# A change to a kernel

A Trainium2 kernel in raw Bass. Each change is traced through the code before it is run; then its result is given, and at the end why.

## The kernel

This version passes the check below. Parts that the changes do not touch are left out, as marked.

~~~python
from contextlib import ExitStack
import concourse.bass as bass
from concourse import mybir
F32 = mybir.dt.float32
BF16 = mybir.dt.bfloat16
I32 = mybir.dt.int32
ALU = mybir.AluOpType
ACT = mybir.ActivationFunctionType
AX_X = mybir.AxisListType.X
ds = bass.ds
P = 128
N = 6250
D = 128
E = 100000
# ... lines 15 to 17 left out
FC = FF // P
EA = 16
HALF = E // 2
EPS = 1e-5
BIG = 1e30
NT = 125
TILES = N // NT
GRP = 5
GROUPS = TILES // GRP
assert TILES * NT == N and GROUPS * GRP == TILES
AW = DH + 1
RW = H * AW
QKV = 3 * D
W = P
G = 14
CH = G * P
NW = N + W
# ... lines 35 to 38 left out
RING = 4
TE = 112
# ... lines 41 to 46 left out
BLK = -(-HALF // CH)
NB = 2 * BLK
# ... lines 49 to 52 left out
ITERS1 = -(-(NB + N // W - RING) // RING)
assert RING * ITERS1 + RING + 4 <= TE <= P
EG = 7
KE = EG * EA
KR = KE - EA
EN = EG * D
NE = G // EG
# ... lines 60 to 66 stand in the diff
        def dram(name, shape, dt):
            return nc.dram_tensor(name, shape, dt, kind="Internal").ap()
        def sb(name, shape, dt=F32):
# ... lines 70 to 85 stand in the diff
        ident = sb("ident", [P, P])
        iota_row = sb("iota_row", [P, P])
        iota_col = sb("iota_col", [P, 1])
        ones = sb("ones", [P, P])
# ... lines 90 to 103 left out
        eps_ln = sb("eps_ln", [P, 1])
        tab_sb = [sb(f"tab_sb{l}", [1, 5 * TE], I32) for l in range(2)]
        iters_sb = sb("iters_sb", [1, 4], I32)
        nj = [sb(f"nj{l}", [P, TE]) for l in range(2)]
        njc = sb("njc", [P, TE])
        ucol = sb("ucol", [P, TE])
        way_sb = sb("way_sb", [P, 2 * TE])
# ... lines 111 to 114 left out
        top = [0]
        def carve(n, start=None):
            if start is not None:
                top[0] = start
            a = arena[:, top[0]:top[0] + n]
            top[0] += n
            assert top[0] <= ARENA, top[0]
            return a
# ... lines 123 to 128 left out
        idx = carve(RING * G).bitcast(I32)
# ... lines 130 to 148 left out
        small = top[0]
        hot0 = RING * G * 2 * D + 2 * G * RW
        wqkv = carve(QKV, hot0)
        w1r = carve(2 * D)[0:EA]
        reql = carve(KE + 1)[0:EA]
        b1row = carve(2 * D)[0:1]
# ... lines 155 to 165 stand in the diff
        dstf = carve(2 * EQ)
# ... lines 167 to 172 stand in the diff
        nch = carve(NB)
        cum = carve(NB)
        spos = carve(NB)
# ... lines 176 to 181 stand in the diff
        h1 = carve(GRP * D)
        h1c = carve(2 * GRP * D)
# ... lines 184 to 198 left out
        outT = carve(W)
        fout = carve(2 * D)
        norm3 = [carve(n) for n in (6, 2, 1, 1)]
        acc1 = carve(2 * NW, max(middle, top[0]))
        deg = carve(NW)
        ps = ctx.enter_context(nc.psum_tensor("ps", [P, 8 * 512], F32))
        def bank(b, n=1):
# ... lines 206 to 222 stand in the diff
        l_qw = [sem(f"l_qw{k}") for k in range(2)]
# ... lines 224 to 248 left out
        block = ctx.enter_context(nc.Block())
# ... lines 250 to 256 stand in the diff
        by_tile = lambda i: nodes[:, 0:N].rearrange("f (p t) -> f t p", t=TILES)[:, ds(i * GRP, GRP), :]
# ... lines 258 to 285 left out
            def link(ins, apart=False):
                ins.then_inc(s_, 1)
                eng.reg_add(made, made, 1)
                if apart:
                    eng.wait_ge(s_, 1)
                eng.wait_ge(s_, made)
            return link
        @block.sync
# ... lines 294 to 312 stand in the diff
                sp.dma_start(v3(idx, RING)[:, r, :], by_lane(i0[ds(off, CH)])).then_inc(l_ix[r], 16)
            def load_heads(chunk, r):
                off = entry0(chunk, 0, NB * CH)
                sp.dma_start(v3(dcol, RING)[:, r, 0:G], by_lane(d0[ds(off, CH)])).then_inc(l_ld[r], 16)
                sp.dma_start(v3(dcol, RING)[:, r, G:DC], by_lane(d0[ds(off + G, CH)])[:, 0:2]).then_inc(l_ld[r], 16)
            def load_line(chunk):
                off = entry0(chunk, 0, NB * CH)
                sp.dma_start(dstb, d0[ds(off, DB)].rearrange("(a n) -> a n", a=1).to_broadcast([P, DB])).then_inc(l_db, 16)
# ... lines 321 to 330 stand in the diff
            bases(sp, (l_dcr, 0), (l_hT, 0))
# ... lines 332 to 367 left out
            row = lambda t: t.rearrange("(a n) -> a n", a=1)
# ... lines 369 to 385 stand in the diff
                    for k, t in enumerate((ln1g, ln1b)):
                        sp.dma_start(ln1_cols[:, k:k + 1], t.rearrange("(p a) -> p a", a=1)).then_inc(s_w4, 16)
                if c == 2:
# ... lines 389 to 391 left out
                    for h in range(2):
                        sp.dma_start(ea1[h * BASE1:h * BASE1 + HALF, :].rearrange("(p c) f -> p (c f)", p=EP),
                                     ea[h * HALF:(h + 1) * HALF, :].rearrange("(p c) f -> p (c f)", p=EP)).then_inc(s_eac, 16)
                if c in (2, 3):
                    w = (w1f, w1b)[c - 2]
                    sp.wait_ge(s_blk, 3)
                    for t in range(EG - 1):
# ... lines 399 to 405 stand in the diff
            for c in range(2):
# ... lines 407 to 411 left out
            for r in range(RING):
                sp.wait_ge(s_init, 3)
                sp.wait_ge(l_ix[r], all_i)
                sp.wait_ge(l_ld[r], all_d if r < 2 else all_f)
            sp.wait_ge(s_init, 3)
            sp.wait_ge(l_db, all_l)
            sp.wait_ge(l_qw[0], all_d)
            sp.wait_ge(l_qw[1], all_e)
# ... lines 420 to 426 stand in the diff
                sp.dma_start(eat_s[:, r, :], ea1[ds(off, CH), :].rearrange("(p g) f -> p (g f)", g=G)).then_inc(m_at[r], 16)
                sp.dma_start(v3(idx1, RING)[:, r, :], i1[ds(off, CH)].rearrange("(p g) -> p g", g=G)).then_inc(m_ix[r], 16)
                sp.dma_start(v3(dcol1, RING)[:, r, :], d1[ds(off, CH)].rearrange("(p g) -> p g", g=G)).then_inc(m_ld[r], 16)
# ... lines 430 to 432 left out
            with sp.Fori(0, GROUPS) as i:
                sp.wait_ge(n_ys, i + 2)
                sp.dma_start(y_tab.rearrange("(p t w) d -> p t (w d)", t=TILES, w=2)[:, ds(i * GRP, GRP), :],
                             v3(yst[:, ds((i % 2) * (GRP * 2 * D), GRP * 2 * D)], GRP)[0:NT, :, :]).then_inc(n_yo, 16)
# ... lines 437 to 443 stand in the diff
            loaded = counter(sp, "loaded", 16)
# ... lines 445 to 447 left out
            def sp_msgs(r, new, a_, b_, c_):
# ... lines 449 to 456 left out
                if c_ is not None:
                    base = sp.value_load(tab_sb[1][0:1, ds(5 * c_ + 1, 1)], min_val=0, max_val=N - W)
# ... lines 459 to 472 left out
        def _(pool):
            g = nc.gpsimd
            g.memset(ident[:, :], 0.0).then_inc(s_const, 1)
            g.memset(ones[:, :], 1.0).then_inc(s_const, 1)
            pool.wait_ge(s_const, 2)
            g.affine_select(out=ident[:, :], in_=ident[:, :], compare_op=ALU.not_equal, fill=1.0, base=0,
# ... lines 479 to 500 stand in the diff
            pool.wait_ge(s_pre, 1)
            pool.dma_start(d0[1:1 + E].rearrange("(h p c) -> p h c", h=2, c=EQ), v3(dstf, 2)[0:EP]).then_inc(s_d0, 16)
            pool.dma_start(one(d1[HALF:BASE1]), fill[0:1, 0:gap]).then_inc(s_ea, 16)
            pool.dma_start(one(d1[END1:ALL1]), fill[0:1, 0:tail]).then_inc(s_ea, 16)
# ... lines 505 to 516 stand in the diff
                pool.dma_start(b1row[:, k * D:(k + 1) * D], row(b)).then_inc(s_w2, 16)
            for k, w in enumerate((w2f, w2b, wu)):
                pool.dma_start(w2wu[:, k * D:(k + 1) * D], w).then_inc(s_w2, 16)
            pool.dma_start(epsc[:, :], row(eps).to_broadcast([P, 1])).then_inc(s_w2, 16)
# ... lines 521 to 529 stand in the diff
                           fill[4:20, 0:gap * EA // 16]).then_inc(s_ea, 16)
            pool.dma_start(ea1[END1:ALL1, :].rearrange("(p a) f -> p (a f)", p=16),
# ... lines 532 to 561 stand in the diff
            landed = counter(pool, "landed", 16)
            asked = counter(pool, "pool_asked", BASE)
            turned_ = counter(pool, "pool_turned", BASE - 1)
            n0 = pool.value_load(iters_sb[0:1, 0:1], min_val=1, max_val=ITERS0)
            kv_s = kv.rearrange("p (u g d) -> p u g d", u=RING, g=G)
            def gather_chunk(r):
                pool.wait_ge(s_init, 3)
                pool.wait_ge(l_ix[r], landed)
# ... lines 570 to 593 left out
            def pool_pass(new, mid, old, out_):
                if new is not None:
                    x3 = v3(xs[:, ds(new * (GRP * D), GRP * D)], GRP)
# ... lines 597 to 607 left out
                if old is not None:
                    pool.wait_ge(n_xT, old + 1)
                    g.tensor_copy(by_tile(old), v3(nTx, GRP)[:, :, 0:NT]).then_inc(n_x1c, 1)
            g.tensor_tensor(rows[:, 1:2, :], rows[:, 1:2, :], rows[:, 2:3, :], ALU.add).then_inc(m_pool, 1)
# ... lines 612 to 615 left out
            pool.wait_ge(n_yo, 16 * GROUPS)
# ... lines 617 to 623 stand in the diff
                pool.wait_ge(m_buf, 4)
# ... lines 625 to 638 left out
            g.memset(mark[:, 1:2], 0.0)
# ... lines 640 to 672 stand in the diff
            first_loads()
            act.wait_ge(s_wmm, 1)
            a.activation(w2u[:, 0:2 * D], bank(0)[:, 0:2 * D], ACT.Copy).then_inc(s_wcp, 1)
            act.wait_ge(s_wmm, 2)
            a.activation(w1blk[KR:KE + 1, :].rearrange("p (k g d) -> p k g d", k=2, g=EG),
                         bank(1)[KR:KE + 1, 0:2 * D].rearrange("p (k d) -> p k d", k=2)[:, :, None, :].to_broadcast([KE + 1 - KR, 2, EG, D]),
                         ACT.Copy).then_inc(s_wcp, 1)
            act.wait_ge(s_wcp, 2)
            for k, w in enumerate((w1f, w1b)):
                act.dma_start(w1blk[KR:KE, (k + 1) * EN - D:(k + 1) * EN], w[D:D + EA, :]).then_inc(s_w3, 16)
            act.wait_ge(s_wmm, 3)
# ... lines 684 to 690 stand in the diff
            plus1 = counter(act, "act_plus1", BASE + 1)
# ... lines 692 to 712 left out
            def penalties(u, r):
# ... lines 714 to 716 left out
                a.activation(v3(penl, RING)[:, r, 0:HW].rearrange("p (h g) -> p h g", h=H)[:, :, 1:G],
                             steps[:, None, 1:G].to_broadcast([P, H, G - 1]), ACT.Copy, scale=-BIG).then_inc(l_penl, 1)
                act.reg_add(plus1, plus1, 1)
            def act_edges(r, new, a_, b_, c_, e_):
                u = r % 2
                if b_ is not None:
                    a.activation(v3(dcr, 2)[:, u, :], v3(dcol, RING)[:, (r + 2) % RING, 1:G + 1], ACT.Identity,
                                 bias=nj[0][:, ds(b_, 1)]).then_inc(l_dcr, 1)
                if c_ is not None:
                    a.activation(uc[:, 1 - u:2 - u], ucol[:, ds(c_, 1)], ACT.Copy)
# ... lines 727 to 733 stand in the diff
                    if a_ is not None:
# ... lines 735 to 760 left out
            def normalised(to, t3, norm):
                for t in range(GRP):
                    last = a.activation(to[:, t, :], t3[:, t, :], ACT.Identity, scale=norm[3][:, t:t + 1], bias=norm[4][:, t:t + 1])
# ... lines 764 to 805 left out
            passes3(act, act_pass)
# ... lines 807 to 813 stand in the diff
            older = counter(act, "act_older", BASE - 2)
# ... lines 815 to 863 left out
        def _(pe):
# ... lines 865 to 891 stand in the diff
                last = tp(bank(0)[:, k * D:(k + 1) * D], w2wu[:, k * D:(k + 1) * D], ident[:, :])
            last.then_inc(s_wmm, 1)
            for k in range(2):
                mm(bank(1)[0:KE + 1, k * D:(k + 1) * D], reql[:, :], w1r[:, k * D:(k + 1) * D], start=True, stop=False)
                last = mm(bank(1)[0:KE + 1, k * D:(k + 1) * D], reql_one[:, :], b1row[:, k * D:(k + 1) * D], start=False, stop=True)
            last.then_inc(s_wmm, 1)
# ... lines 898 to 917 left out
            def queries(u, k, again):
# ... lines 919 to 926 left out
                for t in range(n):
                    last = mm(bank(k)[:, t * D:(t + 1) * D], hotT_s[:, u, s0 + t, :], v3(qwin, 2)[:, u, :])
# ... lines 929 to 989 left out
            def pe_pass(new, mid, old, out_):
# ... lines 991 to 1012 left out
                if mid is not None:
# ... lines 1014 to 1024 left out
                    for t in range(GRP):
                        if t == GRP - 2 and old is not None:
                            turn_rows(new, old, out_)
                        for c in range(FC):
                            if t == 0:
                                pe.wait_ge(n_f1s, mid * FC + (c + 1))
                            last = mm(bank(2, 2)[:, t * D:(t + 1) * D], v3(ffT, FC)[:, c, t * P:(t + 1) * P], fc2_sb[:, c, :],
# ... lines 1032 to 1042 left out
            for c in range(FC):
                last = mm(bank(4)[:, c:c + 1], fc1_sb[:, c * P:(c + 1) * P], ln1_cols[:, 1:2])
            last.then_inc(n_b1, 1)
            pe.sem_inc(n_xTp, 1)
            passes3(pe, pe_pass)
            pe.wait_ge(n_ys, GROUPS + 1)
# ... lines 1049 to 1055 stand in the diff
            now = counter(pe, "pe_now", BASE + 1)
            prev = counter(pe, "pe_prev", BASE - 1)
# ... lines 1058 to 1065 left out
            def attr_T(r):
                pe.wait_ge(m_at[r], landed_)
                for k in range(NE):
                    last = tp(bank(4)[0:KE, k * P:(k + 1) * P], eat_s[:, r, k * KE:(k + 1) * KE], ident[:, :])
# ... lines 1070 to 1074 left out
            def pe_msgs(r, new, a_, b_, c_):
                u = r % 2
                w = 1 - u
                if new is not None:
# ... lines 1079 to 1082 left out
                    for k, (s0, n) in enumerate(PIECES):
                        pe.wait_ge(m_con, piece_)
                        for t in range(s0, s0 + n):
                            last = mm(bank(6 + u)[:, 0:W], yg_s[:, r, t, :], hot1_s[:, u, t, :], start=(t == 0), stop=(t == G - 1))
# ... lines 1087 to 1092 left out
                if a_ is not None:
                    base = pe.value_load(tab_sb[1][0:1, ds(5 * a_ + 1, 1)], min_val=0, max_val=N - W)
# ... lines 1095 to 1123 left out
        @block.vector
        def _(dve):
# ... lines 1126 to 1149 stand in the diff
                link(ts(nch[:, 0:nv], nch[:, 0:nv], 1.0 / W, -0.5 * (W - 1) / W, ALU.mult, ALU.add))
                v.tensor_copy(spos[:, 0:nv], first[:, 0:nv])
                link(ts(nch[:, 0:nv], nch[:, 0:nv], MAGIC, None, ALU.add))
                link(ts(nch[:, 0:nv], nch[:, 0:nv], -MAGIC, 1.0, ALU.add, ALU.add))
                link(v.tensor_tensor_scan(cum[:, 0:nv], ones[:, 0:nv], nch[:, 0:nv], 0.0, op0=ALU.mult, op1=ALU.add))
                step = float(W)
# ... lines 1156 to 1163 left out
                which, below, off, tile, way = (c(n) for n in range(5))
# ... lines 1165 to 1174 left out
                entry = tbe[0:rows_, 0:5].bitcast(I32)
                if l:
                    link(ts(way, which, float(BLK), None, ALU.is_ge))
                    ts(entry[:, 0:1], which, float(CH), None, ALU.mult)
                    ts(entry[:, 1:2], off, float(N - W), None, ALU.min)
                    v.scalar_tensor_tensor(entry[:, 2:3], way, float(NW), off, ALU.mult, ALU.add)
                    v.tensor_copy(entry[:, 4:5], off)
                    ts(entry[:, 3:4], way, float(EN), None, ALU.mult)
                    ts(tbe[0:rows_, 5:6], off, -1.0, None, ALU.mult)
# ... lines 1184 to 1214 stand in the diff
            ts(w2u[:, 2 * D:3 * D], w2wu[:, 2 * D:3 * D], epsc[:, :], None, ALU.mult).then_inc(s_wq, 1)
            dve.wait_ge(s_wq, 3)
            dve.wait_ge(s_init, 3)
            n0 = dve.value_load(iters_sb[0:1, 0:1], min_val=1, max_val=ITERS0)
# ... lines 1219 to 1349 left out
            def normalise(to, t3, norm):
                link(v.reciprocal(norm[3], norm[2]))
                for t in range(GRP):
                    last = ts(to[:, t, :], t3[:, t, :], norm[1][:, 2 * t:2 * t + 1], norm[3][:, t:t + 1], ALU.subtract, ALU.mult)
# ... lines 1354 to 1359 left out
            def dve_pass(new, mid, old, out_):
# ... lines 1361 to 1377 left out
                if new is not None:
# ... lines 1379 to 1383 left out
                    tt(r3, xg(new), v3(bank(0, 2)[:, 0:GRP * D], GRP), ALU.add).then_inc(n_res, 1)
                    dve.wait_ge(n_res, new + 1)
# ... lines 1386 to 1392 stand in the diff
            dve.wait_ge(n_y, GROUPS)
            dve.wait_ge(n_x1c, GROUPS + 1)
# ... lines 1395 to 1401 stand in the diff
            dve.reg_mov(now, BASE + 1)
# ... lines 1403 to 1416 left out
            def hidden_rows(u, j):
# ... lines 1418 to 1420 left out
                rows_ = yg_s[:, u, s0:s0 + n, :]
                tt(rows_, v3(bank(j)[:, 0:n * D], n), rows_, ALU.add).then_inc(m_hid, 1)
                dve.reg_add(block_, block_, 1)
            def dve_msgs(r, new, a_, b_, c_):
# ... lines 1425 to 1436 left out
                if b_ is not None:
                    base = dve.value_load(tab_sb[1][0:1, ds(5 * b_ + 1, 1)], min_val=0, max_val=N - W)
# ... lines 1439 to 1485 left out
~~~

## The check

Each version is built for the chip and then run in the instruction-level simulator with its race detector on. The run must end, and the outputs must be finite and agree with the reference within bounds. A version can fail by a data race, a semaphore race, a deadlock, NaN or inf, wrong values, a read of memory that it has not written, or a refusal by the build. The simulator fills memory that was never written with NaN and refuses most reads of bytes that still belong to an earlier tile. The race detector takes semaphore waits and drains, with what follows from them, as order. Queue order serves between TensorE's matmuls and transposes, except in the row-tile case below; on another engine it does not order a compute instruction's write after an earlier compute instruction's read, whatever the distance. It also counts as data races, when nothing orders them, two engines on one PSUM bank and 32-partition quadrant, reads included; two matmuls from different row tiles of one tiling mode into one bank and quadrant; and two Pool instructions in which different Q7 cores both read or both write the same 16 partitions, the cores being counted from each operand's start partition. A wait on an engine's compute instruction covers its earlier compute instructions. Most reads of SBUF or PSUM bytes last written under another tensor's name are refused, padding included.

## Change 1, to the kernel above

~~~diff
--- before.py
+++ after.py
@@ -60,7 +60,15 @@
 MAGIC = 1.5 * 2 ** 23
 FAR = 1e5
 BASE = 8
-EP, EQ = 125, 400
+EP, EQ = 80, 625
+PT, PG = 49, 7
+PGROUPS = PT // PG
+PN = P * PT
+FULL = N // PT
+LAST = N - FULL * PT
+assert PT == PG * PGROUPS and FULL == P - 1
+WHOLE = 112
+TAB = PN + W
 def gnn_kernel(nc, x, src, dst, ea, wq, wk, wv, w0, ln1g, ln1b, fc1w, fc1b, fc2w, fc2b, ln2g, ln2b,
                req, w1f, b1f, w2f, b2f, w1b, b1b, w2b, b2b, wu, bu, eps, out):
     with ExitStack() as ctx:
@@ -70,16 +78,15 @@
             return ctx.enter_context(nc.sbuf_tensor(name, shape, dt))
         def sem(name):
             return ctx.enter_context(nc.semaphore(name))
-        kvq_tab = dram("kvq_tab", (NW, QKV), F32)
+        kvq_tab = dram("kvq_tab", (TAB, QKV), F32)
         y_tab = dram("y_tab", (2 * N, D), F32)
         d0 = dram("d0", (ALL0 + DC,), F32)
         i0 = dram("i0", (ALL0,), I32)
         d1 = dram("d1", (ALL1,), F32)
         i1 = dram("i1", (ALL1,), I32)
         ea1 = dram("ea1", (ALL1, EA), F32)
-        firsts = [dram(f"first{l}", (NB,), F32) for l in range(2)]
-        tabs = [dram(f"tab{l}", (TE, 5), I32) for l in range(2)]
-        negs = [dram(f"neg{l}", (TE,), F32) for l in range(2)]
+        tab1 = dram("tab1", (TE, 5), I32)
+        neg1 = dram("neg1", (TE,), F32)
         ways = dram("ways", (TE, 2), F32)
         xs = sb("xs", [P, TILES * D])
         nodes = sb("nodes", [P, NW])
@@ -155,11 +162,11 @@
         reql_one = carve(KE + 1)[0:1]
         w2wu = carve(4 * D)
         assert top[0] <= hot0 + 2 * CH
-        xT = carve(2 * GRP * P, 0)
-        KVR = 5
-        BY_POOL = (2, 4, 6, 8)
-        slots = [(0, 0), (1, 0), (3, 0), (2, 0), (4, 0), (0, 1), (3, 1), (1, 1), (4, 1), (2, 1)]
-        kvst = carve(KVR * GRP * QKV)
+        xT = carve(2 * PG * P, 0)
+        KVR = 3
+        slots = [(i % KVR, i // KVR) for i in range(PGROUPS)]
+        uses = [len(range(k, PGROUPS, KVR)) for k in range(KVR)]
+        kvst = carve(KVR * PG * QKV)
         srci = carve(2 * EQ).bitcast(I32)
         srcb = carve(2 * EQ).bitcast(I32)
         dsti = carve(2 * EQ).bitcast(I32)
@@ -167,6 +174,7 @@
         FW = 2304
         assert FW >= ALL0 + DC - 1 - E and FW >= BASE1 - HALF
         fill = carve(FW)
+        assert top[0] <= hot0
         carve(0, small)
         iota_r = carve(64)
         first = carve(NB + 2)
@@ -176,6 +184,10 @@
         hotv = carve(64)
         col = carve(8)
         tbe = carve(16)
+        marki = carve(2 * NB).bitcast(I32)[0:1]
+        markf = carve(2 * NB)[0:1]
+        diag = carve(TE)
+        markb = carve(2 * NB)
         nTa = carve(GRP * NT, 0)
         nTh = carve(GRP * P)
         res = carve(GRP * D)
@@ -206,17 +218,16 @@
             return ps[:, b * 512:(b + n) * 512]
         s_const = sem("s_const"); s_pool = sem("s_pool")
         s_w = sem("s_w"); s_w2 = sem("s_w2"); s_w3 = sem("s_w3"); s_w4 = sem("s_w4"); s_blk = sem("s_blk"); s_dst = sem("s_dst")
-        s_x = [sem(f"s_x{k}") for k in range(GROUPS // 2)]
-        s_xr = sem("s_xr")
+        s_x = [sem(f"s_x{k}") for k in range(4)]
+        s_xb = [sem(f"s_xb{k}") for k in range(2)]; s_xz = sem("s_xz"); s_xr = sem("s_xr")
         s_wmm = sem("s_wmm"); s_wcp = sem("s_wcp")
         s_xTp = sem("s_xTp"); s_xT = sem("s_xT"); s_kv = sem("s_kv")
-        s_ca = sem("s_ca"); s_cv = sem("s_cv"); s_kvo = [sem(f"s_kvo{k}") for k in range(5)]
+        s_ca = sem("s_ca"); s_cv = sem("s_cv"); s_kvo = [sem(f"s_kvo{k}") for k in range(KVR)]
         s_pre = sem("s_pre"); s_d0 = sem("s_d0"); s_arr = sem("s_arr"); s_ea = sem("s_ea"); s_eac = sem("s_eac")
-        s_first = [sem(f"s_first{l}") for l in range(2)]
-        s_tab = sem("s_tab"); s_tabo = [sem(f"s_tabo{l}") for l in range(2)]
-        s_tabi = [sem(f"s_tabi{l}") for l in range(2)]
-        s_dv = sem("s_dv"); s_wq = sem("s_wq"); s_init = sem("s_init");
-        s_njc = sem("s_njc")
+        s_mark = sem("s_mark"); s_markf = sem("s_markf"); s_markb = sem("s_markb")
+        s_tab = sem("s_tab"); s_turn = sem("s_turn"); s_tab0 = sem("s_tab0")
+        s_tabo = sem("s_tabo"); s_tabi = sem("s_tabi")
+        s_dv = sem("s_dv"); s_wq = sem("s_wq"); s_init = sem("s_init")
         l_ix = [sem(f"l_ix{k}") for k in range(RING)]
         l_ld = [sem(f"l_ld{k}") for k in range(RING)]
         l_db = sem("l_db")
@@ -250,7 +261,7 @@
         dst_halves = dst.rearrange("(h p c) -> p h c", h=2, c=EQ)
         src_halves = src.rearrange("(h p c) -> p h c", h=2, c=EQ)
         v3 = lambda a, b: a.rearrange("p (b c) -> p b c", b=b)
-        by_row = lambda t, a, n: t[0:N, :].rearrange("(p t) d -> p t d", t=TILES)[:, a:a + n, :]
+        by_row = lambda t, a, n: t[0:PN, :].rearrange("(p t) d -> p t d", t=PT)[:, a:a + n, :]
         one = lambda a: a.rearrange("(a n) -> a n", a=1)
         acts = lambda j: j // 2 + 1
         vecs = lambda j: (j + 1) // 2
@@ -294,19 +305,24 @@
         def _(sp):
             for k, w in enumerate((wk, wv, wq)):
                 sp.dma_start(wqkv[:, k * D:(k + 1) * D], w).then_inc(s_w, 16)
-            x_rows = x.rearrange("(p t) d -> p t d", t=TILES)
-            span = 2 * GRP
-            for k in range(GROUPS // 2):
-                sp.dma_start(v3(xs[:, :], TILES)[0:NT, k * span:(k + 1) * span, :], x_rows[:, k * span:(k + 1) * span, :]).then_inc(s_x[k], 16)
-                if k == 0:
-                    sp.dma_start(v3(xs[:, :], TILES)[NT:P, :, :], x_rows[0:P - NT, :, :]).then_inc(s_xr, 16)
-            kvst_s = kvst.rearrange("p (u t d) -> p u t d", u=KVR, t=GRP)
+            x3 = v3(xs[:, 0:PT * D], PT)
+            x_rows = x[0:FULL * PT, :].rearrange("(p t) d -> p t d", t=PT)
+            sp.dma_start(x3[0:WHOLE, 0:PG, :], x_rows[0:WHOLE, 0:PG, :]).then_inc(s_x[0], 16)
+            sp.dma_start(x3[WHOLE:FULL, 0:PG, :], x_rows[WHOLE:FULL, 0:PG, :]).then_inc(s_xb[0], 16)
+            sp.dma_start(x3[FULL:P, 0:LAST, :], x[FULL * PT:N, :].rearrange("(p t) d -> p t d", p=1)).then_inc(s_xb[0], 16)
+            sp.wait_ge(s_xz, 1)
+            sp.dma_start(x3[0:WHOLE, PG:3 * PG, :], x_rows[0:WHOLE, PG:3 * PG, :]).then_inc(s_x[1], 16)
+            sp.dma_start(x3[WHOLE:FULL, PG:PT, :], x_rows[WHOLE:FULL, PG:PT, :]).then_inc(s_xb[1], 16)
+            for k in (2, 3):
+                sp.dma_start(x3[0:WHOLE, (2 * k - 1) * PG:(2 * k + 1) * PG, :],
+                             x_rows[0:WHOLE, (2 * k - 1) * PG:(2 * k + 1) * PG, :]).then_inc(s_x[k], 16)
+            kvst_s = kvst.rearrange("p (u t d) -> p u t d", u=KVR, t=PG)
             def store_rows(i):
                 u = slots[i][0]
-                sp.wait_ge(s_ca, acts(i * GRP + GRP - 1))
-                sp.wait_ge(s_cv, vecs(i * GRP + GRP - 1))
-                sp.dma_start(by_row(kvq_tab, i * GRP, GRP)[:, :, 0:QKV], kvst_s[0:NT, u, :, :]).then_inc(s_kvo[u], 16)
-            entry0 = lambda chunk, f, top_: sp.value_load(tab_sb[0][0:1, ds(5 * chunk + f, 1)], min_val=0, max_val=top_)
+                sp.wait_ge(s_ca, acts(i * PG + PG - 1))
+                sp.wait_ge(s_cv, vecs(i * PG + PG - 1))
+                sp.dma_start(by_row(kvq_tab, i * PG, PG), kvst_s[:, u, :, :]).then_inc(s_kvo[u], 16)
+            entry0 = lambda chunk, f, top_: sp.value_load(tab_sb[0][0:1, ds(chunk + f * TE, 1)], min_val=0, max_val=top_)
             by_lane = lambda a: a.rearrange("(p g) -> p g", g=G)
             def load_index(chunk, r):
                 off = entry0(chunk, 0, NB * CH)
@@ -321,10 +337,9 @@
             def load_queries(chunk, u):
                 base = entry0(chunk, 1, N)
                 sp.dma_start(v3(qwin, 2)[:, u, :], kvq_tab[ds(base, W), 2 * D:QKV]).then_inc(l_qw[u], 16)
-            for i in range(GROUPS):
-                if i not in BY_POOL:
-                    store_rows(i)
-            sp.wait_ge(s_tabi[0], 32)
+            for i in range(PGROUPS):
+                store_rows(i)
+            sp.wait_ge(s_tab0, 2)
             sp.wait_ge(s_arr, 16 * 3)
             sp.wait_ge(s_d0, 48)
             n0 = sp.value_load(iters_sb[0:1, 0:1], min_val=1, max_val=ITERS0)
@@ -369,17 +384,20 @@
             def late_loads(c):
                 if c == 0:
                     sp.wait_ge(s_tab, 2)
-                    sp.dma_start(tabs[1], tbe[0:TE, 0:5].bitcast(I32)).then_inc(s_tabo[1], 16)
-                    sp.dma_start(negs[1].rearrange("(p c) -> p c", c=1), tbe[0:TE, 5:6]).then_inc(s_tabo[1], 16)
-                    sp.dma_start(ways, tbe[0:TE, 7:9]).then_inc(s_tabo[1], 16)
+                    sp.dma_start(tab1, tbe[0:TE, 0:5].bitcast(I32)).then_inc(s_tabo, 16)
+                    sp.dma_start(neg1.rearrange("(p c) -> p c", c=1), tbe[0:TE, 5:6]).then_inc(s_tabo, 16)
+                    sp.dma_start(ways, tbe[0:TE, 7:9]).then_inc(s_tabo, 16)
+                    node_rows = x.rearrange("(p t) d -> p t d", t=TILES)
+                    sp.dma_start(v3(xs[:, :], TILES)[0:NT, :, :], node_rows).then_inc(s_xr, 16)
+                    sp.dma_start(v3(xs[:, :], TILES)[NT:P, :, :], node_rows[0:P - NT, :, :]).then_inc(s_xr, 16)
                     sp.dma_start(w0_sb[:, :], w0).then_inc(s_w4, 16)
                     sp.dma_start(fc1_sb[:, :], fc1w).then_inc(s_w4, 16)
                     sp.dma_start(fc2_sb[:, :, :], fc2w.rearrange("(c p) d -> p c d", p=P)).then_inc(s_w4, 16)
                 if c == 1:
-                    sp.wait_ge(s_tabo[1], 48)
-                    sp.dma_start(tab_sb[1][:, :], tabs[1].rearrange("(a e) f -> a (e f)", a=1)).then_inc(s_tabi[1], 16)
-                    sp.dma_start(nj[1][:, :], negs[1].rearrange("(a e) -> a e", a=1).to_broadcast([P, TE])).then_inc(s_tabi[1], 16)
-                    sp.dma_start(way_sb[:, :], ways.rearrange("(a e) f -> a (e f)", a=1).to_broadcast([P, 2 * TE])).then_inc(s_tabi[1], 16)
+                    sp.wait_ge(s_tabo, 48)
+                    sp.dma_start(tab_sb[1][:, :], tab1.rearrange("(a e) f -> a (e f)", a=1)).then_inc(s_tabi, 16)
+                    sp.dma_start(nj[1][:, :], neg1.rearrange("(a e) -> a e", a=1).to_broadcast([P, TE])).then_inc(s_tabi, 16)
+                    sp.dma_start(way_sb[:, :], ways.rearrange("(a e) f -> a (e f)", a=1).to_broadcast([P, 2 * TE])).then_inc(s_tabi, 16)
                     for k, t in enumerate((ln1g, ln1b, fc2b, ln2g, ln2b)):
                         sp.dma_start(rows[:, k, :], row(t).to_broadcast([P, D])).then_inc(s_w4, 16)
                     sp.dma_start(fc1b_sb[:, :], fc1b.rearrange("(c p) -> p c", p=P), allow_slow_non_contiguous=True).then_inc(s_w4, 16)
@@ -399,7 +417,7 @@
                         sp.dma_start(w1blk[t * EA:(t + 1) * EA, (c - 2) * EN + t * D:(c - 2) * EN + (t + 1) * D],
                                      w[D:D + EA, :]).then_inc(s_w4, 16)
             for k in range(KVR):
-                sp.wait_ge(s_kvo[k], 32)
+                sp.wait_ge(s_kvo[k], 16 * uses[k])
             sp.sem_inc(s_init, 1)
             for c in range(2):
                 load_queries(c, c)
@@ -420,7 +438,7 @@
             sp.sem_inc(l_over, 1)
             sp.wait_ge(l_over, 4)
             sp.wait_ge(s_eac, 32)
-            sp.wait_ge(s_tabi[1], 48)
+            sp.wait_ge(s_tabi, 48)
             eat_s = v3(eat, RING)
             def load_chunk(chunk, r):
                 off = sp.value_load(tab_sb[1][0:1, ds(5 * chunk, 1)], min_val=0, max_val=NB * CH)
@@ -437,7 +455,7 @@
                 sp.wait_ge(n_yo, 16 * i + 16)
                 sp.sem_inc(n_yfree, 1)
             sp.wait_ge(s_eac, 32)
-            sp.wait_ge(s_tabi[1], 48)
+            sp.wait_ge(s_tabi, 48)
             sp.wait_ge(m_buf, 4)
             n1 = sp.value_load(iters_sb[0:1, 1:2], min_val=1, max_val=ITERS1)
             spent = counter(sp, "spent", BASE + NP_)
@@ -479,22 +497,15 @@
                             pattern=[[-1, P]], channel_multiplier=1).then_inc(s_const, 1)
             g.iota(iota_row[:, :], [[1, P]], base=0, channel_multiplier=0, allow_small_or_imprecise_dtypes=True).then_inc(s_const, 1)
             g.iota(iota_col[:, :], [[0, 1]], base=0, channel_multiplier=1, allow_small_or_imprecise_dtypes=True).then_inc(s_const, 1)
+            g.iota(iota_r, [[RING, 64]], base=0, channel_multiplier=0, allow_small_or_imprecise_dtypes=True).then_inc(s_const, 1)
             g.memset(fill, 0.0).then_inc(s_pool, 1)
             pool.wait_ge(s_pool, 1)
             g.affine_select(out=fill, in_=fill, compare_op=ALU.not_equal, fill=FAR, base=-1,
                             pattern=[[0, FW]], channel_multiplier=1).then_inc(s_pool, 1)
             pool.wait_ge(s_pool, 2)
             g.memset(fill[0:1, :], -1.0).then_inc(s_pool, 1)
-            g.iota(iota_r, [[RING, 64]], base=0, channel_multiplier=0, allow_small_or_imprecise_dtypes=True).then_inc(s_pool, 1)
-            kvst_s = kvst.rearrange("p (u t d) -> p u t d", u=KVR, t=GRP)
-            def store_rows(i):
-                pool.wait_ge(s_ca, acts(i * GRP + GRP - 1))
-                pool.wait_ge(s_cv, vecs(i * GRP + GRP - 1))
-                pool.dma_start(by_row(kvq_tab, i * GRP, GRP)[:, :, 0:QKV], kvst_s[0:NT, slots[i][0], :, :]).then_inc(s_kvo[slots[i][0]], 16)
             row = lambda t: t.rearrange("(a n) -> a n", a=1)
-            marks = lambda a: a[0:NB * CH].rearrange("(b c) -> b c", c=CH)[:, 0:1]
             gap, tail = BASE1 - HALF, ALL1 - END1
-            spread = lambda l: pool.dma_start(first[:, 0:NB], firsts[l].rearrange("(a b) -> a b", a=1).to_broadcast([P, NB])).then_inc(s_first[l], 16)
             pool.wait_ge(s_pool, 3)
             pool.dma_start(one(d0[0:1]), fill[0:1, 0:1]).then_inc(s_d0, 16)
             pool.dma_start(one(d0[E + 1:ALL0 + DC]), fill[1:2, 0:ALL0 + DC - 1 - E]).then_inc(s_d0, 16)
@@ -505,12 +516,9 @@
             for h, b in ((0, 0), (1, BASE1)):
                 pool.dma_start(d1[b:b + HALF].rearrange("(p c) -> p c", c=EQ), v3(dstf, 2)[0:EP, h, :]).then_inc(s_ea, 16)
             pool.dma_start(one(i0[E:ALL0]), fill[2:3, 0:ALL0 - E].bitcast(I32)).then_inc(s_arr, 16)
-            pool.dma_start(kvq_tab[N:NW, :].rearrange("(p a) f -> p (a f)", p=32), fill[4:36, 0:W * QKV // 32]).then_inc(s_arr, 16)
+            pool.dma_start(kvq_tab[PN:TAB, :].rearrange("(p a) f -> p (a f)", p=32), fill[4:36, 0:W * QKV // 32]).then_inc(s_arr, 16)
             pool.wait_ge(s_pre, 3)
             pool.dma_start(i0[0:E].rearrange("(h p c) -> p h c", h=2, c=EQ), v3(srci, 2)[0:EP]).then_inc(s_arr, 16)
-            store_rows(2)
-            pool.wait_ge(s_d0, 48)
-            pool.dma_start(firsts[0].rearrange("(b c) -> b c", c=1), marks(d0[1:1 + NB * CH]), allow_slow_non_contiguous=True).then_inc(s_first[0], 16)
             pool.wait_ge(s_blk, 3)
             for k, (w, b) in enumerate(((w1f, b1f), (w1b, b1b))):
                 pool.dma_start(w1r[:, k * D:(k + 1) * D], w[D + EA:D + 2 * EA, :]).then_inc(s_w2, 16)
@@ -521,9 +529,6 @@
             pool.dma_start(reql[:, KE:KE + 1], req.rearrange("a f -> f a"), allow_slow_non_contiguous=True).then_inc(s_w2, 16)
             pool.dma_start(b2col[:, 0:1], b2f.rearrange("(p a) -> p a", a=1)).then_inc(s_w2, 16)
             pool.dma_start(b2col[:, 1:2], b2b.rearrange("(p a) -> p a", a=1)).then_inc(s_w2, 16)
-            store_rows(4)
-            pool.wait_ge(s_first[0], 16)
-            spread(0)
             pool.dma_start(one(i1[HALF:BASE1]), fill[2:3, 0:gap].bitcast(I32)).then_inc(s_ea, 16)
             pool.dma_start(one(i1[END1:ALL1]), fill[2:3, 0:tail].bitcast(I32)).then_inc(s_ea, 16)
             pool.dma_start(ea1[HALF:BASE1, :].rearrange("(p a) f -> p (a f)", p=16),
@@ -532,30 +537,18 @@
                            fill[4:20, 0:tail * EA // 16]).then_inc(s_ea, 16)
             for h, b in ((0, 0), (1, BASE1)):
                 pool.dma_start(i1[b:b + HALF].rearrange("(p c) -> p c", c=EQ), v3(srcb, 2)[0:EP, h, :]).then_inc(s_ea, 16)
-            store_rows(6)
             g.memset(eaT[:, :], 1.0)
             g.memset(xb, 0.0)
             g.memset(yb, -BIG)
             g.memset(penl, -BIG).then_inc(s_init, 1)
-            pool.wait_ge(s_ea, 16 * 10)
-            pool.dma_start(firsts[1].rearrange("(b c) -> b c", c=1), marks(d1), allow_slow_non_contiguous=True).then_inc(s_first[1], 16)
-            pool.wait_ge(s_tab, 1)
-            pool.dma_start(tabs[0], tbe[0:TE, 0:5].bitcast(I32)).then_inc(s_tabo[0], 16)
-            pool.dma_start(negs[0].rearrange("(p c) -> p c", c=1), tbe[0:TE, 5:6]).then_inc(s_tabo[0], 16)
-            store_rows(8)
-            pool.wait_ge(s_first[1], 16)
-            spread(1)
-            pool.wait_ge(s_tabo[0], 32)
-            pool.dma_start(tab_sb[0][:, :], tabs[0].rearrange("(a e) f -> a (e f)", a=1)).then_inc(s_tabi[0], 16)
-            pool.dma_start(nj[0][:, :], negs[0].rearrange("(a e) -> a e", a=1).to_broadcast([P, TE])).then_inc(s_tabi[0], 16)
-            pool.wait_ge(s_ca, acts(TILES - 1))
-            pool.wait_ge(s_cv, vecs(TILES - 1))
-            for k in range(KVR):
-                pool.wait_ge(s_kvo[k], 32)
             pool.wait_ge(s_d0, 48)
             pool.wait_ge(s_arr, 16 * 3)
             pool.wait_ge(s_ea, 16 * 10)
-            pool.wait_ge(s_tabi[0], 32)
+            pool.wait_ge(s_tab0, 2)
+            pool.wait_ge(s_ca, acts(PT - 1))
+            pool.wait_ge(s_cv, vecs(PT - 1))
+            for k in range(KVR):
+                pool.wait_ge(s_kvo[k], 16 * uses[k])
             pool.sem_inc(s_init, 1)
             pool.wait_ge(s_init, 3)
             slot_free = counter(pool, "slot_free", BASE - RING + 1)
@@ -617,7 +610,7 @@
             pool.wait_ge(m_buf, 4)
             pool.reg_mov(slot_free, BASE - RING + 1)
             pool.reg_mov(landed, 16)
-            pool.wait_ge(s_tabi[1], 48)
+            pool.wait_ge(s_tabi, 48)
             n1 = pool.value_load(iters_sb[0:1, 1:2], min_val=1, max_val=ITERS1)
             yg_s = yg.rearrange("p (u g d) -> p u g d", u=RING, g=G)
             def gather_edges(r):
@@ -640,33 +633,44 @@
         @block.scalar
         def _(act):
             a = nc.scalar
+            def load_marks(at, start, n):
+                starts = dst[start:start + n * CH].rearrange("(b c) -> c b", c=CH)[0:1, :]
+                act.dma_start(marki[:, at:at + n], starts, allow_slow_non_contiguous=True).then_inc(s_mark, 16)
+            def load_mark(at, start):
+                act.dma_start(marki[:, at:at + 1], one(dst[start:start + 1])).then_inc(s_mark, 16)
+            load_marks(0, 0, NB - 1)
+            load_mark(NB - 1, (NB - 1) * CH)
+            load_marks(NB, 0, BLK - 1)
+            load_mark(NB + BLK - 1, (BLK - 1) * CH)
+            load_marks(NB + BLK, HALF, BLK - 1)
+            load_mark(2 * NB - 1, HALF + (BLK - 1) * CH)
             act.dma_start(v3(dsti, 2)[0:EP], dst_halves).then_inc(s_dst, 16)
             act.dma_start(v3(srci, 2)[0:EP], src_halves).then_inc(s_dst, 16)
-            kvst_s = kvst.rearrange("p (u t d) -> p u t d", u=KVR, t=GRP)
+            kvst_s = kvst.rearrange("p (u t d) -> p u t d", u=KVR, t=PG)
             def act_first(i):
                 act.wait_ge(s_xTp, i + 1)
-                a.activation(v3(xT, 2)[:, i % 2, :], bank(0, 2)[:, 0:GRP * P], ACT.Copy).then_inc(s_xT, 1)
+                a.activation(v3(xT, 2)[:, i % 2, :], bank(0, 2)[:, 0:PG * P], ACT.Copy).then_inc(s_xT, 1)
             act_first(0)
-            for i in range(GROUPS):
-                if i + 1 < GROUPS:
+            for i in range(PGROUPS):
+                if i + 1 < PGROUPS:
                     act_first(i + 1)
                 if slots[i][1]:
                     act.wait_ge(s_kvo[slots[i][0]], 16 * slots[i][1])
-                for t in range(GRP):
-                    j = i * GRP + t
+                for t in range(PG):
+                    j = i * PG + t
                     if j % 2 == 0:
                         act.wait_ge(s_kv, j + 1)
-                        a.activation(kvst_s[0:NT, slots[i][0], t, :], bank(2 + j % 6)[0:NT, 0:QKV], ACT.Copy).then_inc(s_ca, 1)
+                        a.activation(kvst_s[:, slots[i][0], t, :], bank(2 + j % 5)[:, 0:QKV], ACT.Copy).then_inc(s_ca, 1)
             def first_loads():
                 by_lane = lambda a: a.rearrange("(p g) -> p g", g=G)
-                act.wait_ge(s_tabi[0], 32)
+                act.wait_ge(s_tab0, 2)
                 act.wait_ge(s_arr, 16 * 3)
                 act.wait_ge(s_d0, 48)
                 for c in range(RING):
-                    off = act.value_load(tab_sb[0][0:1, ds(5 * c, 1)], min_val=0, max_val=NB * CH)
+                    off = act.value_load(tab_sb[0][0:1, ds(c, 1)], min_val=0, max_val=NB * CH)
+                    act.dma_start(v3(idx, RING)[:, c, :], by_lane(i0[ds(off, CH)])).then_inc(l_ix[c], 16)
                     if c == 0:
                         act.dma_start(dstb, d0[ds(off, DB)].rearrange("(a n) -> a n", a=1).to_broadcast([P, DB])).then_inc(l_db, 16)
-                    act.dma_start(v3(idx, RING)[:, c, :], by_lane(i0[ds(off, CH)])).then_inc(l_ix[c], 16)
                     if c < 2:
                         act.dma_start(v3(dcol, RING)[:, c, 0:G], by_lane(d0[ds(off, CH)])).then_inc(l_ld[c], 16)
                         act.dma_start(v3(dcol, RING)[:, c, G:DC], by_lane(d0[ds(off + G, CH)])[:, 0:2]).then_inc(l_ld[c], 16)
@@ -684,7 +688,6 @@
             a.activation(w2u[:, 0:2 * D], bank(2)[:, 0:2 * D], ACT.Copy).then_inc(s_wcp, 1)
             a.activation(dbu[:, :], bank(3)[0:2, 0:D], ACT.Copy).then_inc(s_wcp, 1)
             act.wait_ge(s_init, 3)
-            act.wait_ge(s_njc, 1)
             n0 = act.value_load(iters_sb[0:1, 0:1], min_val=1, max_val=ITERS0)
             bases(act, (l_penl, 0), (l_paqc, 0), (l_e, 0), (l_cur, 0), (l_avT, 0), (l_sq, 0))
             plus2 = counter(act, "act_plus2", BASE + 1)
@@ -727,7 +730,7 @@
                     act.wait_ge(l_agg, minus3)
                     a.activation(v3(cur, 2)[:, 1 - u, :], bank(5)[:, 0:RW], ACT.Copy).then_inc(l_cur, 1)
                 if e_ is not None:
-                    base = act.value_load(tab_sb[0][0:1, ds(5 * e_ + 1, 1)], min_val=0, max_val=N)
+                    base = act.value_load(tab_sb[0][0:1, ds(e_ + TE, 1)], min_val=0, max_val=N)
                     act.wait_ge(l_ra, minus4)
                     a.activation(nodes[:, ds(base, W)], bank(7)[:, 0:W], ACT.Copy).then_inc(l_avT, 1)
                 if b_ is not None:
@@ -807,7 +810,7 @@
             act.wait_ge(n_yo, 16 * GROUPS)
             a.activation(mark[:, 3:4], eps_ln[:, :], ACT.Copy).then_inc(m_buf, 1)
             act.wait_ge(m_buf, 4)
-            act.wait_ge(s_tabi[1], 48)
+            act.wait_ge(s_tabi, 48)
             n1 = act.value_load(iters_sb[0:1, 1:2], min_val=1, max_val=ITERS1)
             bases(act, (m_eT, 0), (m_con, 0), (m_dcr, 0), (m_sel, 0), (f_r, 0), (f_sd, 0))
             prev = counter(act, "act_prev", BASE - 1)
@@ -865,27 +868,41 @@
             mm = nc.tensor.matmul
             tp = nc.tensor.transpose
             pe.wait_ge(s_const, 5)
-            pe.wait_ge(s_wq, 2)
+            pe.wait_ge(s_wq, 1)
+            pe.wait_ge(s_markf, 1)
+            mm(bank(7)[:, 0:2 * NB], ones[0:1, :], markf).then_inc(s_markb, 1)
             def pe_first(i):
-                pe.wait_ge(s_x[i // 2], 16)
+                pe.wait_ge(s_x[(i + 1) // 2], 16)
+                if i == 0:
+                    pe.wait_ge(s_xb[0], 32)
+                if i == 1:
+                    pe.wait_ge(s_xb[1], 16)
                 if i:
                     pe.wait_ge(s_xT, i)
-                for t in range(GRP):
-                    j = i * GRP + t
-                    last = tp(bank(0, 2)[:, t * P:t * P + NT], xs[0:NT, j * D:(j + 1) * D], ident[0:NT, 0:NT])
+                for t in range(PG):
+                    j = i * PG + t
+                    last = tp(bank(0, 2)[:, t * P:(t + 1) * P], xs[:, j * D:(j + 1) * D], ident[:, :])
                 last.then_inc(s_xTp, 1)
+            def turn_table():
+                pe.wait_ge(s_tab, 1)
+                for f in range(2):
+                    tp(bank(7)[0:1, (f + 1) * TE:(f + 2) * TE], tbe[0:TE, f:f + 1], ident[0:TE, 0:TE])
+                mm(bank(7)[:, 3 * TE:4 * TE], ones[0:TE, :], diag[0:TE, :]).then_inc(s_turn, 1)
             pe_first(0)
-            for i in range(GROUPS):
-                if i + 1 < GROUPS:
+            pe.wait_ge(s_wq, 2)
+            for i in range(PGROUPS):
+                if i + 1 < PGROUPS:
                     pe_first(i + 1)
                 pe.wait_ge(s_xT, i + 1)
-                for t in range(GRP):
-                    j = i * GRP + t
-                    if j >= 6:
-                        pe.wait_ge(*((s_cv, vecs(j - 6)) if j % 2 else (s_ca, acts(j - 6))))
-                    mm(bank(2 + j % 6)[0:NT, 0:QKV], v3(xT, 2)[:, i % 2, t * P:t * P + NT], wqkv[:, :]).then_inc(s_kv, 1)
-            pe.wait_ge(s_ca, acts(TILES - 1))
-            pe.wait_ge(s_cv, vecs(TILES - 1))
+                for t in range(PG):
+                    j = i * PG + t
+                    if j >= 5:
+                        pe.wait_ge(*((s_ca, acts(j - 5)) if j % 2 else (s_cv, vecs(j - 5))))
+                    mm(bank(2 + j % 5)[:, 0:QKV], v3(xT, 2)[:, i % 2, t * P:(t + 1) * P], wqkv[:, :]).then_inc(s_kv, 1)
+                if i == 1:
+                    turn_table()
+            pe.wait_ge(s_ca, acts(PT - 1))
+            pe.wait_ge(s_cv, vecs(PT - 1))
             pe.wait_ge(s_w2, 16 * 11)
             pe.wait_ge(s_blk, 5)
             for k in range(2):
@@ -1049,7 +1066,7 @@
             mm(bank(7)[0:1, 0:1], ones[:, 0:1], ones[:, 0:1]).then_inc(m_buf, 1)
             pe.wait_ge(m_buf, 4)
             pe.wait_ge(s_w3, 32)
-            pe.wait_ge(s_tabi[1], 48)
+            pe.wait_ge(s_tabi, 48)
             n1 = pe.value_load(iters_sb[0:1, 1:2], min_val=1, max_val=ITERS1)
             bases(pe, (m_eTp, 0), (m_u, 0), (m_agg, 0), (f_o, 0), (f_tp, 0))
             last_ = counter(pe, "pe_last", BASE)
@@ -1126,24 +1143,18 @@
             v = nc.vector
             tt, ts = v.tensor_tensor, v.tensor_scalar
             link = linker(dve, s_dv)
+            v.memset(v3(xs[:, 0:PT * D], PT)[96:P, LAST:PT, :], 0.0).then_inc(s_xz, 1)
             v.memset(ps[:, :], 0.0).then_inc(s_wq, 1)
+            dve.wait_ge(s_mark, 16 * 6)
+            v.tensor_copy(markf, marki).then_inc(s_markf, 1)
             dve.wait_ge(s_w, 48)
             ts(wqkv[:, 2 * D:QKV], wqkv[:, 2 * D:QKV], DH ** -0.5, None, ALU.mult).then_inc(s_wq, 1)
             v.memset(w1blk[:, :], 0.0).then_inc(s_blk, 1)
             v.memset(reql[:, :], 0.0).then_inc(s_blk, 1)
             v.memset(b2col[:, :], 0.0).then_inc(s_blk, 1)
-            dve.wait_ge(s_dst, 32)
-            v.tensor_copy(dstf[0:EP], dsti[0:EP]).then_inc(s_pre, 1)
-            ts(v3(srcb, 2)[0:EP, 0, :], v3(srci, 2)[0:EP, 0, :], 2.0, None, ALU.mult)
-            ts(v3(srcb, 2)[0:EP, 1, :], v3(srci, 2)[0:EP, 1, :], 2.0, 1.0, ALU.mult, ALU.add).then_inc(s_pre, 1)
-            dve.wait_ge(s_pre, 2)
-            ts(srci[0:EP], srci[0:EP], 3.0, None, ALU.mult).then_inc(s_pre, 1)
-            link(v.memset(reql_one[:, :], 0.0))
-            v.memset(reql_one[:, KE:], 1.0).then_inc(s_blk, 1)
-            v.memset(eps_ln[:, :], EPS).then_inc(s_blk, 1)
             def chunk_table(l):
                 nv, rows_ = NB, TE
-                dve.wait_ge(s_first[l], 32)
+                link(v.tensor_copy(first[:, 0:NB], markb[:, l * NB:(l + 1) * NB]))
                 v.memset(first[:, 0:1], 0.0)
                 link(v.memset(first[:, NB:NB + 1], float(N - 1)))
                 link(tt(nch[:, 0:nv], first[:, 1:nv + 1], first[:, 0:nv], ALU.subtract))
@@ -1184,31 +1195,43 @@
                     ts(tbe[0:rows_, 7:8], way, -1.0, 1.0, ALU.mult, ALU.add)
                     link(v.tensor_copy(tbe[0:rows_, 8:9], way))
                 else:
-                    ts(entry[:, 0:1], which, float(CH), None, ALU.mult)
-                    v.tensor_copy(entry[:, 1:2], off)
-                    ts(entry[:, 2:5], tbe[0:rows_, 10:13], 0.0, None, ALU.mult)
+                    ts(tbe[0:rows_, 0:1], which, float(CH), None, ALU.mult)
+                    v.tensor_copy(tbe[0:rows_, 1:2], off)
                     link(ts(tbe[0:rows_, 5:6], off, -1.0, None, ALU.mult))
+                    link(ts(diag[0:rows_, :], ident[0:rows_, 0:rows_], tbe[0:rows_, 5:6], None, ALU.mult))
                 dve.sem_inc(s_tab, 1)
-            kvst_s = kvst.rearrange("p (u t d) -> p u t d", u=KVR, t=GRP)
-            dve.wait_ge(s_const, 5)
-            link(v.memset(tbe, 0.0))
-            dve.wait_ge(s_pool, 4)
-            for i in range(GROUPS):
+            dve.wait_ge(s_const, 6)
+            v.memset(tbe, 0.0)
+            dve.wait_ge(s_markb, 1)
+            link(v.tensor_copy(markb, bank(7)[:, 0:2 * NB]))
+            chunk_table(0)
+            dve.wait_ge(s_dst, 32)
+            v.tensor_copy(dstf[0:EP], dsti[0:EP]).then_inc(s_pre, 1)
+            ts(v3(srcb, 2)[0:EP, 0, :], v3(srci, 2)[0:EP, 0, :], 2.0, None, ALU.mult)
+            ts(v3(srcb, 2)[0:EP, 1, :], v3(srci, 2)[0:EP, 1, :], 2.0, 1.0, ALU.mult, ALU.add).then_inc(s_pre, 1)
+            dve.wait_ge(s_pre, 2)
+            ts(srci[0:EP], srci[0:EP], 3.0, None, ALU.mult).then_inc(s_pre, 1)
+            link(v.memset(reql_one[:, :], 0.0))
+            v.memset(reql_one[:, KE:], 1.0).then_inc(s_blk, 1)
+            v.memset(eps_ln[:, :], EPS).then_inc(s_blk, 1)
+            kvst_s = kvst.rearrange("p (u t d) -> p u t d", u=KVR, t=PG)
+            for i in range(PGROUPS):
                 if slots[i][1]:
                     dve.wait_ge(s_kvo[slots[i][0]], 16 * slots[i][1])
-                for t in range(GRP):
-                    j = i * GRP + t
+                for t in range(PG):
+                    j = i * PG + t
                     if j % 2:
                         dve.wait_ge(s_kv, j + 1)
-                        v.tensor_copy(kvst_s[0:NT, slots[i][0], t, :], bank(2 + j % 6)[0:NT, 0:QKV]).then_inc(s_cv, 1)
-                if i == 6:
-                    chunk_table(0)
+                        v.tensor_copy(kvst_s[:, slots[i][0], t, :], bank(2 + j % 5)[:, 0:QKV]).then_inc(s_cv, 1)
+                if i == 2:
+                    dve.wait_ge(s_turn, 1)
+                    v.tensor_copy(tab_sb[0][0:1, 0:2 * TE], bank(7)[0:1, TE:3 * TE]).then_inc(s_tab0, 1)
+                    link(v.tensor_copy(nj[0][:, :], bank(7)[:, 3 * TE:4 * TE]))
+                    ts(njc[:, :], nj[0][:, :], iota_col[:, :], None, ALU.subtract).then_inc(s_tab0, 1)
             bases(dve, (l_hot, 0), (l_prod, 0), (l_dif, 0), (l_paq, 0), (l_ml, 0), (l_xy, 0), (l_d, 0), (l_pva, 0), (l_pvb, 0), (l_av, 0))
-            dve.wait_ge(s_ca, acts(TILES - 1))
+            dve.wait_ge(s_ca, acts(PT - 1))
+            dve.wait_ge(s_cv, vecs(PT - 1))
             v.tensor_copy(columns, iota_row[:, :])
-            dve.wait_ge(s_tabi[0], 32)
-            ts(njc[:, :], nj[0][:, :], iota_col[:, :], None, ALU.subtract).then_inc(s_njc, 1)
-            dve.wait_ge(s_tabo[0], 32)
             chunk_table(1)
             dve.wait_ge(s_w2, 16 * 11)
             link(ts(epsc[:, :], epsc[:, :], 1.0, None, ALU.add))
@@ -1386,7 +1409,7 @@
                     statistics(r3, n_v[0], norm1)
                     dve.wait_ge(n_s[0], new + 1)
                     scales(norm1, n_r[0])
-            dve.wait_ge(s_xr, 16)
+            dve.wait_ge(s_xr, 32)
             dve.wait_ge(n_b1, 1)
             ts(fc1_sb[:, :], fc1_sb[:, :], ln1_cols[:, 0:1], None, ALU.mult).then_inc(n_fc1, 1)
             passes3(dve, dve_pass)
@@ -1395,7 +1418,7 @@
             dve.wait_ge(m_pool, 3)
             v.memset(mark[:, 0:1], 0.0).then_inc(m_buf, 2)
             dve.wait_ge(m_buf, 4)
-            dve.wait_ge(s_tabi[1], 48)
+            dve.wait_ge(s_tabi, 48)
             n1 = dve.value_load(iters_sb[0:1, 1:2], min_val=1, max_val=ITERS1)
             bases(dve, (m_hot, 0), (m_hid, 0), (m_acc, 0), (f_x, 0), (f_var, 0), (f_out, 0))
             last_ = counter(dve, "dve_last", BASE)
~~~

### Trace

1. Hunks in order.
- Constants: EP, EQ = 80, 625; PT=49, PG=7, PGROUPS=7, FULL=127, LAST=27, PN=6272, TAB=6400.
- `kvq_tab` grows; `firsts`, `tabs`, `negs` become `tab1`, `neg1`.
- Arena: `xT`, `kvst` resized, `slots` redefined, `uses` added; `marki`, `markf`, `diag`, `markb` carved after `tbe`.
- Semaphores: `s_x`, `s_xb`, `s_xz`, `s_mark*`, `s_turn`, `s_tab0`; `s_first`, `s_njc` removed.
- SP: split x loads, all row stores, a late reload of `xs`.
- Pool: `iota_r` moved, stores and table round trip removed.
- ACT: mark loads, 7-tile groups, bank cycle of 5, `tab_sb[0]` index `c` and `e_ + TE`.
- PE: mark broadcast, `turn_table`, 128-wide tiles.
- DVE: early `chunk_table(0)`, table copied out of bank 7, `s_xr` 32.

2. x loads. 127*49=6223 and 6250-6223=27, so partition 127 holds t 0..26. DVE `v.memset(v3(xs...)[96:P, LAST:PT, :], 0.0)` covers partitions 96..127, t 27..48, starting at a quadrant. SP's first three loads touch t 0..6 and partition 127's t 0..26: disjoint. Is a later load racing the memset? `sp.wait_ge(s_xz, 1)` stands before every load of t>=7 on partitions 96..126. For the PE, i=0 takes `s_x[0]` and `s_xb[0]` 32; i=1 takes `s_x[1]` (t 7..20) and `s_xb[1]`; i=3 takes `s_x[2]` (21..34); i=6 takes `s_x[3]` (35..48). Loads 1..3 were issued after `s_xz`, so the zeros are ordered too. No NaN enters a transpose.

3. Transposes and `xT`. `t*P` up to 896 columns in banks 0-1, each 128-wide block inside one bank (t=3 is 384..511, t=4 starts bank 1). `pe_first(i+1)` waits `s_xT` i+1 before overwriting. ACT writes `xT[(i+1)%2]` after `s_xTp` i+2, which follows the matmuls of group i-1 on the PE. Ordered.

4. Bank cycle `2 + j % 5`: banks 2..6. j=5 waits `s_ca` acts(0)=1; j=6 waits `s_cv` vecs(1)=1; j=48 waits vecs(43)=22, where j=43 is the 22nd odd tile. The parity flip matches the odd distance 5. Final counts: acts(48)=25, vecs(48)=24, as incremented. Bank 7 stays free for the tables.

5. `kvst` slots: i=0..6 use slots 0,1,2,0,1,2,0; uses [3,2,2]. Before i=3 both engines wait `s_kvo[0]` 16, before i=6 32. SP's store of i=1 waits acts(13)=7 and vecs(13)=7, matching tiles 0..13. Each semaphore has one store in flight. Rows 0..6271 are stored and `kvq_tab[PN:TAB]` is filled by 32 partitions of 1536 floats (FW 2304). A query window from base 6250 ends at 6378, inside 6400; rows 6250..6271 are zero.

6. Arena. `xT` 1792, `kvst` to 9856, four buffers of 1250 to 14856, `fill` to 17160. Asserted <= `hot0`, which exceeds 14336+28*RW; with H*DH near 128 that is about 18,000. Do the earlier `first_loads` overwrite `fill` or `srcb` still read by `s_ea` DMAs, now that the chain through Pool's `s_ea` wait is gone? Those destinations (`idx`, `dcol`, `dstb`) are not at printed offsets, apart from `idx`, carved after left-out lines. The reservation of `hot0 + 2*CH` for the hot buffers suggests they lie above it; no printed line shows an overlap. The new 448 columns follow `tbe` beyond `small`.

7. Marks. BLK=28, NB=56, CH=1792. Loads: 55 strided elements need 98560 <= 100000, then element 98560; 27 plus dst[48384]; 27 from 50000, then dst[98384]. Columns 0..55, 56..83, 84..111 are all filled by six DMAs; DVE waits `16 * 6`. These equal the former marks of `d0[1:]` and `d1` at multiples of CH. `markf` converts to float, and `mm(bank(7)[:, 0:2 * NB], ones[0:1, :], markf)` follows `s_markf`, `s_wq` 1 (the PSUM memset) and `s_const` 5, which covers `ones`. DVE reads after `s_markb`.

8. `chunk_table(0)`. `iota_r` is now the sixth `s_const` increment, all on Pool, and DVE waits 6. `tbe` memset is covered by the linked copy to `markb`. `first` is copied under link before its memsets. Column 5 is linked before `diag` reads it; `diag` is linked before `sem_inc(s_tab, 1)`. The left-out middle is unchanged.

9. `turn_table`. PE waits `s_tab` 1. Transposes of [112,1] land at bank 7 columns 112..223 and 224..335, the broadcast sum at 336..447: within 512. The preceding DVE read of columns 0..111 came before `s_tab`. The K=1 matmul and these are separated by that chain as well. DVE copies [0:1, 112:336] to `tab_sb[0][0:1, 0:224]` with conversion to int32, so field f sits at f*TE: `chunk + f * TE` and `e_ + TE` agree. Values up to 100352 are whole and below 2^24. `nj[0]` is linked before `njc`.

10. Cycle? PE j=6 needs a DVE copy, which needs `chunk_table(0)`, which needs `s_markb`, issued before any transpose, and `s_dst`, from ACT's opening DMAs. `turn_table` at i=1 needs only `s_tab` 1, already signalled before DVE's loop. DVE's `s_turn` wait is after i=2, whose tiles PE issues after turning. No cycle.

11. Removed waits. `s_njc`: ACT's `first_loads` and Pool wait `s_tab0` 2, whose second increment is `njc` itself. `s_tabo[0]` guarded `tbe` against `chunk_table(1)`: the PE is now the reader and `s_turn` orders it. SP reads `tbe` after `s_tab` 2.

12. Late `xs` reload follows `s_tab` 2, after DVE waited all `s_ca` and `s_cv`, hence after all transposes. `dve.wait_ge(s_xr, 32)` covers both DMAs. Does Pool read `xs` sooner in `pool_pass`? Those waits are left out; nothing printed shows it running ahead of DVE.

13. Edge halves: 2*80*625=100000; `s_d0` 3, `s_arr` 3, `s_ea` 10 DMAs keep their counts. `s_init` still gets three increments.

14. Nothing printed fails. The riskiest access is the reload of `xs` over bytes the PE transposed, closed by `sp.wait_ge(s_tab, 2)` behind DVE's waits on `s_ca` and `s_cv`. The forecast is a pass, with residual doubt on the hidden arena offsets and Pool waits.

Verdict before the run: it passes the check (chance of passing: 80 in 100).

### Result

The version passed the check. It also gave the right result on a Trainium2 chip.

## Why change 1 passed

A near version failed with a data race:

~~~text
PsumBankConflict: PSUM bank conflict (core 0): PE WRITE(ps) and the earlier DVE READ(ps) both use PSUM bank 5, partitions 0-31, and nothing orders them: the earlier instruction is DVE instruction #9 and engine PE is only synchronized with DVE instructions through #4.
Prior Instruction I-5776 : DVE TensorCopy wait:S[s_markb]>=1 out=[dt.float32@arena_set+31328:[[32864, 128], [1, 56]]] in=[dt.float32@ps_set+2944:[[4096, 128], [1, 56]]]  update:S[s_dv]++1
[cut]
~~~

From that version to this one (the hunks that bear on the fault; 2 others are left out):

~~~diff
--- before.py
+++ after.py
@@ -188,4 +188,5 @@
         markf = carve(2 * NB)[0:1]
         diag = carve(TE)
+        markb = carve(2 * NB)
         nTa = carve(GRP * NT, 0)
         nTh = carve(GRP * P)
@@ -660,8 +661,8 @@
                     if j % 2 == 0:
                         act.wait_ge(s_kv, j + 1)
-                        a.activation(kvst_s[:, slots[i][0], t, :], bank(2 + j % 6)[:, 0:QKV], ACT.Copy).then_inc(s_ca, 1)
+                        a.activation(kvst_s[:, slots[i][0], t, :], bank(2 + j % 5)[:, 0:QKV], ACT.Copy).then_inc(s_ca, 1)
             def first_loads():
                 by_lane = lambda a: a.rearrange("(p g) -> p g", g=G)
-                act.wait_ge(s_tab0, 3)
+                act.wait_ge(s_tab0, 2)
                 act.wait_ge(s_arr, 16 * 3)
                 act.wait_ge(s_d0, 48)
@@ -870,5 +871,5 @@
             pe.wait_ge(s_wq, 1)
             pe.wait_ge(s_markf, 1)
-            mm(bank(5)[:, QKV:QKV + 2 * NB], ones[0:1, :], markf).then_inc(s_markb, 1)
+            mm(bank(7)[:, 0:2 * NB], ones[0:1, :], markf).then_inc(s_markb, 1)
             def pe_first(i):
                 pe.wait_ge(s_x[(i + 1) // 2], 16)
@@ -886,6 +887,6 @@
                 pe.wait_ge(s_tab, 1)
                 for f in range(2):
-                    tp(bank(3 + f)[0:1, QKV:QKV + TE], tbe[0:TE, f:f + 1], ident[0:TE, 0:TE])
-                mm(bank(2)[:, QKV:QKV + TE], ones[0:TE, :], diag[0:TE, :]).then_inc(s_turn, 1)
+                    tp(bank(7)[0:1, (f + 1) * TE:(f + 2) * TE], tbe[0:TE, f:f + 1], ident[0:TE, 0:TE])
+                mm(bank(7)[:, 3 * TE:4 * TE], ones[0:TE, :], diag[0:TE, :]).then_inc(s_turn, 1)
             pe_first(0)
             pe.wait_ge(s_wq, 2)
@@ -896,7 +897,7 @@
                 for t in range(PG):
                     j = i * PG + t
-                    if j >= 6:
-                        pe.wait_ge(*((s_cv, vecs(j - 6)) if j % 2 else (s_ca, acts(j - 6))))
-                    mm(bank(2 + j % 6)[:, 0:QKV], v3(xT, 2)[:, i % 2, t * P:(t + 1) * P], wqkv[:, :]).then_inc(s_kv, 1)
+                    if j >= 5:
+                        pe.wait_ge(*((s_ca, acts(j - 5)) if j % 2 else (s_cv, vecs(j - 5))))
+                    mm(bank(2 + j % 5)[:, 0:QKV], v3(xT, 2)[:, i % 2, t * P:(t + 1) * P], wqkv[:, :]).then_inc(s_kv, 1)
                 if i == 1:
                     turn_table()
@@ -1154,6 +1155,5 @@
             def chunk_table(l):
                 nv, rows_ = NB, TE
-                dve.wait_ge(s_markb, 1)
-                link(v.tensor_copy(first[:, 0:NB], bank(5)[:, QKV + l * NB:QKV + (l + 1) * NB]))
+                link(v.tensor_copy(first[:, 0:NB], markb[:, l * NB:(l + 1) * NB]))
                 v.memset(first[:, 0:1], 0.0)
                 link(v.memset(first[:, NB:NB + 1], float(N - 1)))
@@ -1202,5 +1202,7 @@
                 dve.sem_inc(s_tab, 1)
             dve.wait_ge(s_const, 6)
-            link(v.memset(tbe, 0.0))
+            v.memset(tbe, 0.0)
+            dve.wait_ge(s_markb, 1)
+            link(v.tensor_copy(markb, bank(7)[:, 0:2 * NB]))
             chunk_table(0)
             dve.wait_ge(s_dst, 32)
@@ -1221,13 +1223,13 @@
                     if j % 2:
                         dve.wait_ge(s_kv, j + 1)
-                        v.tensor_copy(kvst_s[:, slots[i][0], t, :], bank(2 + j % 6)[:, 0:QKV]).then_inc(s_cv, 1)
+                        v.tensor_copy(kvst_s[:, slots[i][0], t, :], bank(2 + j % 5)[:, 0:QKV]).then_inc(s_cv, 1)
                 if i == 2:
                     dve.wait_ge(s_turn, 1)
-                    for f in range(2):
-                        v.tensor_copy(tab_sb[0][0:1, f * TE:(f + 1) * TE], bank(3 + f)[0:1, QKV:QKV + TE]).then_inc(s_tab0, 1)
-                    link(v.tensor_copy(nj[0][:, :], bank(2)[:, QKV:QKV + TE]))
+                    v.tensor_copy(tab_sb[0][0:1, 0:2 * TE], bank(7)[0:1, TE:3 * TE]).then_inc(s_tab0, 1)
+                    link(v.tensor_copy(nj[0][:, :], bank(7)[:, 3 * TE:4 * TE]))
                     ts(njc[:, :], nj[0][:, :], iota_col[:, :], None, ALU.subtract).then_inc(s_tab0, 1)
             bases(dve, (l_hot, 0), (l_prod, 0), (l_dif, 0), (l_paq, 0), (l_ml, 0), (l_xy, 0), (l_d, 0), (l_pva, 0), (l_pvb, 0), (l_av, 0))
             dve.wait_ge(s_ca, acts(PT - 1))
+            dve.wait_ge(s_cv, vecs(PT - 1))
             v.tensor_copy(columns, iota_row[:, :])
             chunk_table(1)
~~~

The easiest break was the chunk-start row that the PE broadcasts into PSUM for DVE to read, while the PE goes on to the projection matmuls. By the check above and the Trainium skill's PSUM page, two engines on one bank and 32-partition quadrant conflict when nothing orders them, even in disjoint columns.

The near version put the row in `bank(5)[:, QKV:QKV + 2 * NB]` and cycled matmuls through `bank(2 + j % 6)`. The message's input offset 2944 is 5*512 + 384, the l=0 copy. DVE #9 is that copy and #4 the `s_wq` scaling, the PE's last wait on DVE there. Matmul j=3 writes bank 5 and, being below 6, waits for no reader; likely it is the other party, since the PE instruction is cut.

Here the row sits in `bank(7)[:, 0:2 * NB]`, and `2 + j % 5` stays in banks 2 to 6. DVE copies the row once into `markb` after `s_markb`, so `chunk_table` no longer reads PSUM. The PE next writes bank 7 in `turn_table`, after `pe.wait_ge(s_tab, 1)`, which DVE raises after that copy. DVE's two table reads of bank 7 follow `s_turn`, and `pe.wait_ge(s_cv, vecs(PT - 1))` covers them before later use.

The trace in hindsight. The forecast was right. Steps 4 and 9 decided it: "Bank 7 stays free for the tables", and the DVE read "came before `s_tab`". Two details are off, and neither changes the outcome. Step 2 gives `s_x[3]` to i=6, but `(i + 1) // 2` makes i=5, whose tiles are t 35..41, the first group to wait for it. Step 6 says that `hot0` exceeds 14336+28*RW, but it equals that sum. The rest of the recount agrees: `vecs(43)` is 22, `acts(48)` 25, `vecs(48)` 24; table columns end at 447; 55*1792 is 98560; `fill` ends at 17160.

Step 6 rested on left-out arena lines and a guess at H*DH, and step 12 on left-out `pool_pass` waits; the run shows no fault from either in the simulator. Step 14 named the `xs` reload as riskiest, while the near run failed on a PSUM bank. Step 9 did not follow DVE's last bank 7 reads to the PE's later use; the `s_cv` wait closes that.

To carry over. When a side result is parked in a PSUM bank, list every bank that the neighbouring matmul cycle writes, its first unguarded trips included, and find the wait that orders the reader before the next write to that bank, whatever the columns.
